# A change to a kernel

A Trainium2 kernel in raw Bass. Each change is traced through the code before it is run; then its result is given, and at the end why.

## The inputs

From the reference program:

~~~python
kernel_name = 'mk_seq_preln_d1_jaxref_r8_11cc29'
~~~

The reference program's inputs, by name, type and shape:

~~~text
L0_attn_x: float32 [4, 256, 512]
L0_attn_in_proj_w: float32 [18560, 512]
L0_attn_conv_w: float32 [10240, 1, 4]
L0_attn_conv_b: float32 [10240]
L0_attn_dt_bias: float32 [128]
L0_attn_A_log: float32 [128]
L0_attn_D: float32 [128]
L0_attn_norm_w: float32 [8192]
L0_attn_out_proj_w: float32 [512, 8192]
L0_ffn_w1: float32 [1792, 512]
L0_ffn_w1_scale: float32 [14, 4]
L0_ffn_w3: float32 [1792, 512]
L0_ffn_w3_scale: float32 [14, 4]
L0_ffn_w2: float32 [512, 1792]
L0_ffn_w2_scale: float32 [4, 14]
~~~

## The kernel

This version passes the check below. Parts that the changes do not touch are left out, as marked.

~~~python
from contextlib import ExitStack
import concourse.bass as bass
from concourse import mybir
F32 = mybir.dt.float32
F32R = mybir.dt.float32r
BF16 = mybir.dt.bfloat16
ALU = mybir.AluOpType
ACT = mybir.ActivationFunctionType
AX = mybir.AxisListType.X
P = 128
B, S, HID = 4, 256, 512
H, HD, N, G, K = 128, 64, 128, 8, 4
INTER = H * HD
TOK = B * S
HALF = TOK // 2
TT = TOK // P
KD = HID // P
TILES = INTER // P
TPG = TILES // G
PAR = K + 3
FF = 1792
FC = 256
NFC = FF // FC
# ... lines 24 to 31 stand in the diff
    def at(self, g, j, n):
        return g * (TPG * self.step + self.win) + j * self.step + (self.start + n)
    def window(self, g, n):
# ... lines 35 to 51 stand in the diff
    with eng.Fori(0, (NFC - 3) // 2) as p:
        chunk(2 * p + 1, 1, True, False)
        chunk(2 * p + 2, 0, True, False)
# ... lines 55 to 62 stand in the diff
        def sem(name):
            return ctx.enter_context(nc.semaphore(name))
        xhi = sb("xhi", [P, KD, TOK], F32R)
        xlo = sb("xlo", [P, KD, TOK], F32R)
        gated = sb("gated", [P, TPG, TOK])
        resid = sb("resid", [P, TT, HID])
# ... lines 69 to 74 left out
        g_hi = sb("g_hi", [P, 2, 4, P], F32R)
        g_lo = sb("g_lo", [P, 2, 4, P], F32R)
        v = sb("v", [P, 2, HALF])
        hs = sb("hs", [P, 2, TOK])
        gate = sb("gate", [P, 2, TOK])
# ... lines 80 to 90 stand in the diff
        dt = sb("dt", [P, TT, H])
        ident = sb("ident", [P, P])
        upto = sb("upto", [P, P])
        ones = sb("ones", [P, 1])
        par_sb = sb("par_sb", [P, TILES, PAR])
# ... lines 96 to 101 left out
        qs = sb("qs", [P, 2, 4])
        qr = sb("qr", [P, 2, 4])
        flat = gated[:, :, :].rearrange("p a f -> p (a f)")
        xn = flat[:, 0:2 * HID].rearrange("p (a f) -> p a f", a=2)
        pre = [flat[:, i * TOK:(i + 1) * TOK] for i in range(TPG)]
# ... lines 107 to 114 stand in the diff
        s1_sb, s3_sb, s2_sb = [xdt[:, i, 0:NFC * 8].rearrange("p (c n k) -> p c n k", c=NFC, n=2) for i in range(3)]
        up_hi = [w_hi[:, :, :, :].rearrange("p a b f -> p (a b) f"), wo_hi[:, 0:4, :]]
        up_lo = [w_lo[:, :, :, :].rearrange("p a b f -> p (a b) f"), wo_lo[:, 0:4, :]]
# ... lines 118 to 122 left out
            return up[par_].rearrange("p k (w f) -> p w k f", w=2)[:, w, :, :]
        ht_hi = g_hi[:, :, 0:2, :]
        ht_lo = g_lo[:, :, 0:2, :]
# ... lines 126 to 136 stand in the diff
        s_x = [sem(f"x{t}_loaded") for t in range(TT)]
        s_par = sem("params_loaded")
# ... lines 139 to 144 stand in the diff
        s_dve = sem("vector_chain")
        s_mv = sem("moments")
        s_held_a = sem("held_scalar")
# ... lines 148 to 156 left out
        s_ln = sem("softplus_log")
        s_expa = sem("exp_a_log")
        s_halved = sem("taps_halved")
# ... lines 160 to 170 stand in the diff
        ready = Tally(sem("proj_ready"), 8, 4, 4)
        taken = Tally(sem("proj_taken"), 8, 4, 4)
        tap = Tally(sem("tap_done"), 6, 2, 4)
        convs = Tally(sem("conv_inner"), 12, 4, 8)
        tanh = Tally(sem("tanh_done"), 8, 4, 4)
# ... lines 176 to 185 stand in the diff
        sacc = Tally(sem("squares_added"), 2, 2)
        woraw = Tally(sem("wo_raw_loaded"), 0, 16)
        woscaled = Tally(sem("wo_scaled"), 0, 1)
        wohi = Tally(sem("wo_upper"), 0, 1)
        wolo = Tally(sem("wo_lower"), 1, 1)
        varr = Tally(sem("var_ready"), 0, 0, 1)
        rdone = Tally(sem("rms_done"), 0, 0, 1)
        rroot = Tally(sem("rms_root"), 0, 0, 1)
        zeroed = Tally(sem("squares_zeroed"), 1, 0, 1)
        ghi = Tally(sem("g_upper"), 1, 0, 16)
        glo = Tally(sem("g_lower"), 2, 0, 16)
        gused = Tally(sem("g_used"), 2, 0, 16)
        oadded = Tally(sem("out_added"), 2, 0, TT)
        cbr = Tally(sem("cb_ready"), 1, 0, 1)
        cbd = Tally(sem("cb_done"), 3, 0, 3)
# ... lines 201 to 213 left out
        block = ctx.enter_context(nc.Block())
        def halves(t, h):
            return t[:, h * HALF:(h + 1) * HALF]
# ... lines 217 to 221 left out
        def _(sp):
            for t in range(0, TT, 2):
                sp.dma_start(resid[:, t, :], x[t * P:(t + 1) * P, :]).then_inc(s_x[t], 16)
            sp.dma_start(wdt_raw, wdt).then_inc(s_wdt, 16)
            sp.dma_start(bias_bc, dt_bias.partition_broadcast(P)).then_inc(s_par, 16)
            def load_pair(n, before):
                for i in range(2):
                    if before is not None:
                        sp.wait_ge(split.sem, before + (i - 1))
# ... lines 231 to 264 stand in the diff
            over_tiles(sp, step, window)
            sp.wait_ge(yready.sem, yready.window(G - 1, 0))
            sp.wait_ge(mdone.sem, mdone.window(G - 1, 0))
            def load_ffn(c, first):
                for w, src in enumerate((w1, w3, w2)):
                    if not first:
                        sp.wait_ge(f_hid, 3 * c + w - 2)
                        sp.wait_ge(f_lod, 3 * c + w - 2)
                    sp.dma_start(f_raw[w], src[c, :, :].rearrange("p (k f) -> p k f", k=f_raw[w].shape[1]))\
                        .then_inc(f_ld[w], 16)
            sp.dma_start(s1_sb[:, :, :, :], s1.partition_broadcast(P)).then_inc(s_ffs, 16)
            sp.dma_start(s3_sb[:, :, :, :], s3.partition_broadcast(P)).then_inc(s_ffs, 16)
            sp.dma_start(s2_sb[:, :, :, :], s2.partition_broadcast(P)).then_inc(s_ffs, 16)
# ... lines 278 to 285 left out
        def _(pool):
            e = nc.gpsimd
            pool.sem_inc(gdone.sem, 2)
            pool.sem_inc(sacc.sem, 2)
            pool.sem_inc(glo.sem, 2)
            pool.sem_inc(wolo.sem, 1)
            e.memset(ident[:, :], 0.0).then_inc(s_const, 1)
            e.memset(upto[:, :], 1.0).then_inc(s_const, 1)
            e.memset(after, 1.0).then_inc(s_const, 1)
            e.memset(minus_half[:, :], -0.5).then_inc(s_const, 1)
            pool.wait_ge(s_const, 4)
            e.affine_select(out=ident[:, :], in_=ident[:, :], compare_op=ALU.not_equal, fill=1.0,
                            base=0, pattern=[[-1, P]], channel_multiplier=1).then_inc(s_const, 1)
            e.affine_select(out=upto[:, :], in_=upto[:, :], compare_op=ALU.is_ge, fill=0.0,
# ... lines 300 to 305 stand in the diff
                cols = slice(first, first + count)
                e.tensor_scalar(rstd[:, cols], mv[:, cols, 1:2].rearrange("p t a -> p (t a)"), EPS, None, ALU.add)\
                    .then_inc(n["var"], 1)
                pool.wait_ge(n["var"], at)
                e.tensor_tensor(rstd[:, cols], rstd[:, cols], minus_half[:, cols], ALU.pow).then_inc(n["rstd"], 1)
# ... lines 311 to 316 left out
            def split_piece(slot, i, parts):
                pool.wait_ge(upper.sem, parts + (i + 1))
                e.tensor_tensor(w_lo[:, slot, i, :], w_raw[:, i, :],
                                w_hi[:, slot, i, :].bitcast(F32), ALU.subtract).then_inc(split.sem, 1)
            def split_pair(slot, parts):
                for i in range(2):
# ... lines 323 to 330 stand in the diff
                e.tensor_tensor(wo_lo[:, bass.ds(j, 1), :].rearrange("p a f -> p (a f)"), wo_raw[:, :],
                                wo_hi[:, bass.ds(j, 1), :].rearrange("p a f -> p (a f)").bitcast(F32),
                                ALU.subtract).then_inc(wolo.sem, 1)
                pool.wait_ge(ghi.sem, ghi.at(g, 0, 0))
                pool.wait_ge(glo.sem, glo.at(g, 0, 0))
                for h in range(2):
                    pool.wait_ge(ysum.sem, ysum.at(g, j, h + 1))
                    pool.wait_ge(taken.sem, taken.at(g, j, 0))
                    e.tensor_tensor(gated[:, bass.ds(j, 1), h * HALF:(h + 1) * HALF],
                                    hs[:, par_:par_ + 1, h * HALF:(h + 1) * HALF],
                                    gate[:, par_:par_ + 1, h * HALF:(h + 1) * HALF], ALU.mult)\
                        .then_inc(gdone.sem, 1)
                pool.wait_ge(zeroed.sem, zeroed.at(g, 0, 0))
                for h in range(2):
                    if nxt:
                        pool.wait_ge(gdone.sem, gdone.at(g, j, h + 1))
                        pool.wait_ge(sacc.sem, sacc.at(g, j, h))
                        pool.sem_inc(s_held_p)
                        one = gated[:, bass.ds(j, 1), h * HALF:(h + 1) * HALF].rearrange("p a f -> p (a f)")
                        e.tensor_tensor(sq[:, :], one, one, ALU.mult).then_inc(sqs.sem, 1)
                    pool.wait_ge(sqs.sem, sqs.at(g, j, h + 1))
                    e.tensor_tensor(halves(sqacc, h), halves(sqacc, h), sq[:, :], ALU.add)\
                        .then_inc(sacc.sem, 1)
# ... lines 354 to 405 left out
        def _(act):
# ... lines 407 to 432 left out
            def tap3(h, weights, nready, vfree, banks=proj):
                act.wait_ge(ready.sem, nready)
                if vfree is not None:
                    act.wait_ge(silu.sem, vfree)
                act.wait_ge(s_halved, 2)
                act.sem_inc(s_held_a)
                e.activation(v[:, h, :], banks[h][:, :], ACT.Identity, bias=weights(K), scale=weights(K - 1))\
                    .then_inc(tap.sem, 1)
            def tile_weights(t):
                return lambda k: par_sb[:, bass.ds(t, 1), k:k + 1].rearrange("p a b -> p (a b)")
            def bc_weights(g, i):
                return lambda k: parbc_sb[:, bass.ds(g, 1), i, k:k + 1].rearrange("p a b -> p (a b)")
            def hs_tanh(dst, h, ntaken):
                act.wait_ge(taken.sem, ntaken)
                e.activation(halves(dst, h), v[:, h, :], ACT.Tanh).then_inc(tanh.sem, 1)
            def gate_tanh(dst, h, nready):
                act.wait_ge(ready.sem, nready)
                e.activation(halves(dst, h), proj[h][:, :], ACT.Tanh, scale=0.5).then_inc(tanh.sem, 1)
# ... lines 451 to 455 left out
            e.activation(dte, dte, ACT.Exp, scale=-1.0).then_inc(s_exp, 1)
# ... lines 457 to 459 left out
            e.activation(dtl, dtu, ACT.Ln).then_inc(s_ln, 1)
# ... lines 461 to 464 left out
            tap3(0, w, 3, 1, bc_banks[0][1])
            tap3(1, w, 4, 2, bc_banks[0][1])
            hs_tanh(bc[:, 1, :], 0, 3)
            hs_tanh(bc[:, 1, :], 1, 4)
# ... lines 469 to 490 stand in the diff
            gate_tanh(gate[:, 0, :], 1, 8)
            def bc_tile(g, i, r0, k0, s0):
                w = bc_weights(g, i)
                for h in range(2):
# ... lines 495 to 555 stand in the diff
                        act.wait_ge(sacc.sem, sacc.at(g, j, h))
                        e.activation(sq[:, :], gated[:, bass.ds(j, 1), h * HALF:(h + 1) * HALF]
                                     .rearrange("p a f -> p (a f)"), ACT.Square).then_inc(sqs.sem, 1)
            def window(g, nxt):
                def g_upper(i):
                    t, kk = i // 2, i % 2
                    if i == 0:
                        act.wait_ge(gdone.sem, gdone.window(g, 0))
                    act.wait_ge(gused.sem, gused.window(g, i - 1))
                    act.wait_ge(glo.sem, glo.window(g, i - 1))
                    e.copy(g_hi[:, kk, :, :], gated[:, 4 * kk:4 * kk + 4, t * P:(t + 1) * P]).then_inc(ghi.sem, 1)
                if nxt:
                    act.wait_ge(yready.sem, yready.window(g, 0))
                    bc_tile(g + 1, 0, ready.window(g, 0), taken.window(g, 0), silu.window(g, 0))
                g_upper(0)
                g_upper(1)
                if nxt:
# ... lines 573 to 582 stand in the diff
                        if i in (6, 10):
                            weights_upper(0, 0, i // 8)
                        if i >= 7 and i % 2:
# ... lines 586 to 588 left out
            def weights_upper(c, par_, w):
                act.wait_ge(f_deq, 3 * c + w + 1)
                e.copy(f_split(up_hi, down_hi, par_, w), f_raw[w]).then_inc(f_hid, 1)
            over_tiles(act, step, window)
            act.wait_ge(gused.sem, gused.window(G - 1, 2 * TT))
            act.wait_ge(glo.sem, glo.window(G - 1, 16))
# ... lines 595 to 619 left out
        @block.tensor
        def _(pe):
            e = nc.tensor
            def three(o, hi_l, lo_l, hi_r, lo_r, first, last):
                e.matmul(o, hi_l, hi_r, start=first, stop=False)
# ... lines 625 to 631 stand in the diff
            def turn_x(n, t, src):
                pe.wait_ge(n["x"], t + 1)
                ring = 2 if n is n2 else 4
                if t >= ring:
                    pe.wait_ge(n["lower"], t - ring + 1)
                for k in range(KD):
                    mm = e.transpose(turned_to(n, t)[:, k * P:(k + 1) * P], src[:, k * P:(k + 1) * P], ident[:, :])
                mm.then_inc(n["turned"], 1)
            pe.wait_ge(s_const, 7)
# ... lines 641 to 643 left out
            for h in range(2):
                pe.wait_ge(n1["lower"], TT // 2 * (h + 1))
                for k in range(KD):
                    mm = three(ybank[h][:, :], wo_hi[:, 0, k * P:(k + 1) * P], wo_lo[:, 0, k * P:(k + 1) * P],
# ... lines 648 to 650 left out
            def project(slot, piece, h, nsplit, nfree, banks=proj):
# ... lines 652 to 654 left out
                for k in range(KD):
                    mm = three(banks[h][:, :], w_hi[:, slot, piece, k * P:(k + 1) * P],
# ... lines 657 to 665 left out
            for h in range(2):
                pe.wait_ge(s_dtc, h + 1)
                for c in range(TT // 2):
                    first = h * HALF + c * P
                    mm = e.transpose(dt_turned[h][:, c * P:(c + 1) * P], dt_heads[:, first:first + P], ident[:, :])
# ... lines 671 to 674 left out
            for c in range(TT):
                mm = e.matmul(ybank[c // 4][:, (c % 4) * P:(c % 4 + 1) * P], dta[:, c * P:(c + 1) * P],
                              upto[:, :], start=True, stop=True)
            mm.then_inc(s_cum, 1)
            for b in range(B):
                mm = e.matmul(misc[:, b * P:(b + 1) * P], after, dta[:, 2 * b * P:(2 * b + 1) * P],
                              start=True, stop=True)
            mm.then_inc(s_cum, 1)
            for n in range(CUM_AFTER + 1, 8):
                first_unit(n)
            def cbs(nsilu):
                pe.wait_ge(silu.sem, nsilu)
                for b in range(B):
                    first, second = 2 * b * P, (2 * b + 1) * P
                    cols = slice(b * P, (b + 1) * P)
                    e.matmul(diff[0][:, cols], bc[:, 0, first:first + P], bc[:, 1, first:first + P], start=True, stop=True)
# ... lines 691 to 746 stand in the diff
                        if n == 2:
# ... lines 748 to 754 stand in the diff
                mm.then_inc(varr.sem, 1)
                pe.wait_ge(wolo.sem, wolo.window(g, 0))
                pe.wait_ge(ysum.sem, ysum.window(g, 0))
                for i in range(16):
                    t, kk = i // 2, i % 2
                    pe.wait_ge(glo.sem, glo.window(g, i + 1))
                    if kk == 0 and t >= 2:
                        pe.wait_ge(oadded.sem, oadded.window(g, t - 1))
                    for k in range(4):
                        first, last = kk == 0 and k == 0, kk == 1 and k == 3
# ... lines 765 to 768 left out
                        mm = e.matmul(o, g_lo[:, kk, k, :], wo_hi[:, kt, :], start=False, stop=last)
# ... lines 770 to 776 left out
            def gate_up(c, par_, t, first):
# ... lines 778 to 781 left out
                for k in range(KD):
                    mm = three(proj[t % 2][:, :],
# ... lines 784 to 787 left out
            def down(c, par_, t):
# ... lines 789 to 791 left out
                for k in range(2):
                    mm = three(ybank[t % 2][:, :], ht_hi[:, t % 2, k, :], ht_lo[:, t % 2, k, :],
# ... lines 794 to 796 left out
            def chunk(c, par_, nxt, first):
                for t in range(TT):
# ... lines 799 to 813 left out
                    for k in range(2):
                        mm = e.transpose(diff[t % 2][:, k * P:(k + 1) * P], fh[:, 2 + t % 2, k * P:(k + 1) * P], ident[:, :])
                    mm.then_inc(f_tr, 1)
# ... lines 817 to 819 left out
        @block.vector
        def _(dve):
            e = nc.vector
            links = [0]
            def link(ins):
# ... lines 825 to 831 stand in the diff
            dve.sem_inc(f_h, 2)
            dve.sem_inc(f_htl, 2)
            dve.sem_inc(f_acc, 2)
# ... lines 835 to 840 left out
            def x_lower(n, t):
                dve.wait_ge(n["upper"], t + 1)
                cols = slice(t * P, (t + 1) * P)
                e.tensor_tensor(xlo[:, :, cols], turned_to(n, t)[:, :].rearrange("p (k f) -> p k f", k=KD),
                                xhi[:, :, cols].bitcast(F32), ALU.subtract).then_inc(n["lower"], 1)
# ... lines 846 to 861 left out
            def conv_rest(h, weights, ntap, nconv, between=(), banks=proj):
                dve.wait_ge(tap.sem, ntap)
                dst, src = per_batch(v[:, h, :]), per_batch(banks[h][:, :])
                for d in range(1, K):
                    if d > 1:
                        dve.wait_ge(convs.sem, nconv + (d - 1))
                    e.scalar_tensor_tensor(dst[:, :, d:S], src[:, :, 0:S - d], weights(K - 1 - d),
                                           dst[:, :, d:S], ALU.mult, ALU.add)\
                        .then_inc(taken.sem if d == K - 1 else convs.sem, 1)
                    if d <= len(between):
                        between[d - 1]()
            def tile_weights(t):
                return lambda k: par_sb[:, bass.ds(t, 1), k:k + 1].rearrange("p a b -> p (a b)")
# ... lines 875 to 880 left out
            def gate_silu(dst, h, ntanh):
                dve.wait_ge(tanh.sem, ntanh)
                e.scalar_tensor_tensor(halves(dst, h), halves(dst, h), 1.0, proj[h][:, :], ALU.add, ALU.mult)\
                    .then_inc(taken.sem, 1)
# ... lines 885 to 920 left out
            w = tile_weights(0)
            conv_rest(0, w, 5, 8, banks=diff)
            conv_rest(1, w, 6, 10, banks=diff)
            for h in range(2):
                hs_silu(hs[:, 0, :], h, h + 5)
# ... lines 926 to 987 stand in the diff
                        bc_tile(g + 1, i, tap.window(g, 0), convs.window(g, 0), tanh.window(g, 0),
                                bc_banks[1][i])
                dve.wait_ge(varr.sem, varr.window(g, 1))
                e.tensor_scalar(rg[:, :], misc[:, 0:TT], 1.0 / (TPG * P), 4.0 * EPS, ALU.mult, ALU.add)\
# ... lines 992 to 994 left out
                for t in range(TT):
                    dve.wait_ge(gused.sem, gused.window(g, 2 * t + 2))
                    dve.wait_ge(oadded.sem, oadded.window(g, t - 1))
                    e.scalar_tensor_tensor(resid[:, t, :], ybank[t % 2][:, :], rg[:, t:t + 1], resid[:, t, :],
# ... lines 999 to 1007 stand in the diff
                        if t == 0:
                            dve.wait_ge(gdone.sem, gdone.window(g, 0))
# ... lines 1010 to 1028 left out
            def requantise(dst, src, t, blocks):
                for n in range(blocks):
                    cols = slice(n * QB, (n + 1) * QB)
                    ins = e.tensor_scalar(dst[:, cols], src[:, cols], qr[:, t % 2, n:n + 1], qs[:, t % 2, n:n + 1],
# ... lines 1033 to 1086 left out
    gate, hs, bm, cm = w[:TILES], w[TILES:2 * TILES], w[2 * TILES:2 * TILES + G], w[2 * TILES + G:2 * TILES + 2 * G]
# ... lines 1088 to 1119 left out
~~~

## The check

Each version is built for the chip and then run in the instruction-level simulator with its race detector on. The run must end, and the outputs must be finite and agree with the reference within bounds. A version can fail by a data race, a semaphore race, a deadlock, NaN or inf, wrong values, a read of memory that it has not written, or a refusal by the build. The simulator fills memory that was never written with NaN and refuses most reads of bytes that still belong to an earlier tile.

## Change 1, to the kernel above

~~~diff
--- before.py
+++ after.py
@@ -24,8 +24,8 @@
 QB = 128
 FP8_MAX = 448.0
 EPS = 1e-5
-UNITS = 4
-NB = 3 * B
+OWN, PAST = 2, 2
+PARTS = 3
 class Tally:
     def __init__(self, sem, start, step, window=0):
         self.sem, self.start, self.step, self.win = sem, start, step, window
@@ -35,17 +35,15 @@
         return g * (TPG * self.step + self.win) + (TPG * self.step + self.start + n)
 def over_tiles(eng, step, window):
     with eng.Fori(0, G - 1) as g:
-        with eng.Fori(0, TPG // 2 - 1) as p:
-            step(g, 2 * p, 0, True, True, True)
-            step(g, 2 * p + 1, 1, True, True, True)
-        step(g, TPG - 2, 0, True, True, True)
-        step(g, TPG - 1, 1, True, True, False)
+        with eng.Fori(0, TPG // 2) as p:
+            step(g, 2 * p, 0, True, True)
+            step(g, 2 * p + 1, 1, True, True)
         window(g, True)
     with eng.Fori(0, TPG // 2 - 1) as p:
-        step(G - 1, 2 * p, 0, True, True, True)
-        step(G - 1, 2 * p + 1, 1, True, True, True)
-    step(G - 1, TPG - 2, 0, True, False, True)
-    step(G - 1, TPG - 1, 1, False, False, False)
+        step(G - 1, 2 * p, 0, True, True)
+        step(G - 1, 2 * p + 1, 1, True, True)
+    step(G - 1, TPG - 2, 0, True, False)
+    step(G - 1, TPG - 1, 1, False, False)
     window(G - 1, False)
 def over_chunks(eng, chunk):
     chunk(0, 0, True, True)
@@ -55,8 +53,8 @@
     chunk(NFC - 2, 1, True, False)
     chunk(NFC - 1, 0, False, False)
 def mamba_ffn(nc, x, win, wdt, par, parbc, dt_bias, a_log, wout, w1, w3, w2, s1, s3, s2, out):
-    sums = nc.dram_tensor("sums", (H, TOK), F32, kind="Internal").ap()
-    offsets = nc.dram_tensor("offsets", (P, TILES, 2 * NB), F32, kind="Internal").ap()
+    rows = nc.dram_tensor("rows", (H, 2, PARTS, B, P), BF16, kind="Internal").ap()
+    faded = nc.dram_tensor("faded", (H, HALF), F32, kind="Internal").ap()
     with ExitStack() as ctx:
         def sb(name, shape, dt=F32):
             return ctx.enter_context(nc.sbuf_tensor(name, shape, dt))
@@ -80,11 +78,11 @@
         xdt = sb("xdt", [P, TT, P])
         M = sb("M", [P, 6, HALF])
         bc = M[:, 0:4, :].rearrange("p (a u) f -> p a (u f)", a=2)
-        M_own = [M[:, a:a + 2, :].rearrange("p a f -> p (a f)") for a in (0, 4)]
-        M_past = [M[:, 2, :], M[:, 3, :]]
         cb = sb("cb", [P, 3, HALF])
-        row = sb("row", [P, 2, TOK])
-        offset = sb("offset", [P, 2, 2 * NB])
+        row_r = sb("row_r", [P, 2, HALF], BF16)
+        row_l = sb("row_l", [P, 2, P], BF16)
+        fade_l = sb("fade_l", [P, 2, HALF])
+        fade_s = sb("fade_s", [P, H, B])
         sq = sb("sq", [P, HALF])
         after, bias_bc, nega_bc = [sq[:, i * P:(i + 1) * P] for i in range(3)]
         sqacc = sb("sqacc", [P, TOK])
@@ -107,8 +105,9 @@
         dtv, dte, dtu, dtl, dtq, dta = pre[1:7]
         wdt_raw = pre[7][:, 0:HID]
         dt_heads = xdt[:, :, :].rearrange("p t f -> p (t f)")
-        acum = dtv
-        offset_all = flat[:, 4 * TOK:4 * TOK + TILES * 2 * NB]
+        acum, rem = dtv, dtu
+        parts = flat[:, 4 * TOK:6 * TOK].bitcast(BF16)[:, 0:PARTS * TOK].rearrange("p (k f) -> p k f", k=PARTS)
+        faded_sb = pre[7][:, HALF:TOK]
         f_pair = M[:, 0:4, :].rearrange("p k (w f) -> p w k f", w=2)
         f_raw = [f_pair[:, 0, :, :], f_pair[:, 1, :, :], cb[:, 0:2, :]]
         fh = flat[:, 3 * TOK:4 * TOK].rearrange("p (a f) -> p a f", a=4)
@@ -126,11 +125,10 @@
         def bank(name):
             return ctx.enter_context(nc.psum_tensor(name, [P, HALF], F32))
         proj = [bank("proj0"), bank("proj1")]
-        own = ctx.enter_context(nc.psum_tensor("own", [P, 2 * HALF], F32))
-        diff = [own[:, 0:HALF], own[:, HALF:2 * HALF]]
+        decay = [ctx.enter_context(nc.psum_tensor(f"decay{z}", [P, 2 * HALF], F32)) for z in range(2)]
+        diff = [decay[0][:, 0:HALF], decay[0][:, HALF:2 * HALF]]
         ybank = [bank("y0"), bank("y1")]
-        trb = bank("trb")
-        misc = bank("misc")
+        misc, trb = decay[1][:, 0:HALF], decay[1][:, HALF:2 * HALF]
         xbank = proj + diff
         nbank = [trb, misc]
         bc_banks = ((diff, proj), (proj, diff))
@@ -139,6 +137,7 @@
         s_wdt = sem("wdt_loaded")
         s_ffs = sem("ffn_scales_loaded")
         s_const = sem("consts_made")
+        s_marks = sem("batch_marks_copied")
         s_wdt_split = sem("wdt_split")
         n1 = {k: sem(f"norm1_{k}") for k in ("var", "rstd", "x", "turned", "upper", "lower")}
         n2 = {k: sem(f"norm2_{k}") for k in ("var", "rstd", "x", "turned", "upper", "lower")}
@@ -160,11 +159,15 @@
         s_dta = sem("dt_times_a")
         s_cum = sem("cumulative_sums")
         s_cumread = sem("cumulative_sums_read")
-        s_offt = sem("offsets_transposed")
-        s_off = sem("offsets_copied")
+        s_part = [sem(f"exact_part{k}") for k in range(PARTS)]
+        s_rest = [sem(f"rest_of_parts{k}") for k in range(2)]
+        s_fade_s = sem("fade_of_s_made")
+        s_fade_l = sem("fade_of_l_made")
         s_rows = sem("rows_stored")
         s_raw = [sem("w_raw0_loaded"), sem("w_raw1_loaded")]
-        s_row = [sem("row_head0_loaded"), sem("row_head1_loaded")]
+        s_rowq = [sem("rows_even_loaded"), sem("rows_odd_loaded")]
+        s_fade = sem("fade_of_l_loaded")
+        s_faded = sem("fade_of_l_stored")
         s_out = sem("out_stored")
         split = Tally(sem("w_split"), 6, 2, 2)
         upper = Tally(sem("w_upper"), 6, 2, 2)
@@ -176,10 +179,11 @@
         silu = Tally(sem("silu_done"), 6, 2, 4)
         turned = Tally(sem("hs_transposed"), 0, 2)
         xdts = Tally(sem("xdt_done"), 1, 2)
-        dbound = Tally(sem("diff_bounded"), 0, 2)
-        edone = Tally(sem("exp_done"), 0, UNITS)
-        mdone = Tally(sem("decay_done"), 2, UNITS)
-        yready = Tally(sem("y_ready"), 1, 2)
+        dready = Tally(sem("diff_ready"), 0, OWN)
+        dbound = Tally(sem("diff_bounded"), 0, OWN)
+        edone = Tally(sem("exp_done"), 0, OWN)
+        mdone = Tally(sem("decay_done"), 0, PAST + OWN)
+        yready = Tally(sem("y_ready"), 0, 2)
         ysum = Tally(sem("y_summed"), 2, 2)
         gdone = Tally(sem("gated_done"), 2, 2)
         sqs = Tally(sem("squares_done"), 0, 2)
@@ -231,34 +235,45 @@
                     sp.dma_start(w_raw[:, i, :], win[n, i, :, :]).then_inc(s_raw[i], 16)
             for k, n in enumerate((1, 0, 2)):
                 load_pair(n, 2 * k if k else None)
-            def load_row(t, head):
-                sp.dma_start(row[:, head, :],
-                             sums[bass.ds(2 * t + head, 1), :].rearrange("a f -> (a f)").partition_broadcast(P))\
-                    .then_inc(s_row[head], 16)
-            def load_offset(t, par_):
-                sp.dma_start(offset[:, par_, :], offsets[:, bass.ds(t, 1), :].rearrange("p a k -> p (a k)"))\
-                    .then_inc(s_row[0], 16)
-            for h in range(2):
-                sp.wait_ge(s_cumread, h + 1)
-                sp.dma_start(halves(sums, h), halves(acum, h)).then_inc(s_rows, 16)
-            sp.wait_ge(s_rows, 32)
-            load_row(0, 0)
-            load_row(0, 1)
-            sp.wait_ge(s_off, 6)
-            sp.dma_start(offsets.rearrange("p t k -> p (t k)"), offset_all).then_inc(s_rows, 16)
-            sp.wait_ge(s_rows, 48)
-            def step(g, j, par_, nxt, nxt2, ahead):
+            def load_rows(t, par_):
+                for z in range(2):
+                    for head in range(2):
+                        first = 32 * (2 * z + head)
+                        src = rows[bass.ds(2 * t + head, 1), z, :, :, :]
+                        sp.dma_start(row_r[first:first + PARTS, par_, :], src.rearrange("a k b l -> (a k) (b l)"))\
+                            .then_inc(s_rowq[par_], 16)
+                        sp.dma_start(row_l[first + PARTS:first + PARTS + PARTS * B, par_, :],
+                                     src.rearrange("a k b l -> (a k b) l")).then_inc(s_rowq[par_], 16)
+            def load_fade(t):
+                for head in range(2):
+                    sp.dma_start(fade_l[:, head, :], faded[bass.ds(2 * t + head, 1), :]
+                                 .rearrange("a f -> (a f)").partition_broadcast(P)).then_inc(s_fade, 16)
+            sp.wait_ge(s_const, 12)
+            for q in range(1, 4):
+                sp.dma_start(row_r[32 * q + PARTS:32 * q + PARTS + PARTS * B, :, :],
+                             row_r[PARTS:PARTS + PARTS * B, :, :]).then_inc(s_marks, 16)
+            sp.wait_ge(s_fade_l, 2)
+            sp.dma_start(faded, faded_sb).then_inc(s_faded, 16)
+            for k in range(PARTS):
+                sp.wait_ge(s_part[k], 1)
+                for z in range(2):
+                    sp.dma_start(rows[:, z, k, :, :],
+                                 parts[:, k, :].rearrange("h (b z l) -> h z b l", b=B, z=2)[:, z, :, :])\
+                        .then_inc(s_rows, 16)
+            sp.wait_ge(s_faded, 16)
+            load_fade(0)
+            sp.wait_ge(s_rows, 32 * PARTS)
+            load_rows(0, 0)
+            def step(g, j, par_, nxt, nxt2):
                 sp.wait_ge(wolo.sem, wolo.at(g, j, 0))
                 sp.dma_start(wo_raw[:, :], wout[TPG * g + j, :, :]).then_inc(woraw.sem, 16)
                 if nxt:
-                    sp.wait_ge(edone.sem, edone.at(g, j, 2))
-                    load_offset(TPG * g + j + 1, 1 - par_)
-                    load_row(TPG * g + j + 1, 0)
+                    sp.wait_ge(dready.sem, dready.at(g, j, 0))
+                    load_rows(TPG * g + j + 1, 1 - par_)
+                    sp.wait_ge(mdone.sem, mdone.at(g, j, PAST))
+                    load_fade(TPG * g + j + 1)
                 if nxt2:
                     load_pair(9 * g + j + 3, split.at(g, j, 0))
-                if nxt:
-                    sp.wait_ge(edone.sem, edone.at(g, j, 4))
-                    load_row(TPG * g + j + 1, 1)
             def window(g, nxt):
                 if nxt:
                     load_pair(9 * g + 11, split.window(g, 0))
@@ -300,6 +315,13 @@
                             base=0, pattern=[[1, P]], channel_multiplier=-1).then_inc(s_const, 1)
             e.affine_select(out=after, in_=after, compare_op=ALU.is_gt, fill=0.0,
                             base=0, pattern=[[-1, P]], channel_multiplier=1).then_inc(s_const, 1)
+            e.memset(row_r[0:PARTS + PARTS * B, :, :], 0.0).then_inc(s_const, 1)
+            e.memset(row_l[:, :, :], 1.0).then_inc(s_const, 1)
+            columns = row_r[0:PARTS + PARTS * B, :, :].rearrange("p a (b f) -> p a b f", b=B)
+            for k in range(PARTS):
+                pool.wait_ge(s_const, 9 + k)
+                e.affine_select(out=columns, in_=columns, compare_op=ALU.not_equal, fill=-1.0, base=-PARTS - B * k,
+                                pattern=[[0, 2], [-1, B], [0, P]], channel_multiplier=1).then_inc(s_const, 1)
             e.memset(ones[:, :], 1.0).then_inc(s_const, 1)
             def roots(n, nmv, at, first, count):
                 pool.wait_ge(s_mv, nmv)
@@ -323,8 +345,13 @@
                     split_piece(slot, i, parts)
             split_pair(1, 0)
             split_pair(0, 2)
+            pool.wait_ge(s_part[0], 1)
+            e.tensor_tensor(rem, acum, parts[:, 0, :], ALU.subtract).then_inc(s_rest[0], 1)
+            pool.wait_ge(s_rest[0], 1)
+            pool.wait_ge(s_part[1], 1)
+            e.tensor_tensor(parts[:, 2, :], rem, parts[:, 1, :], ALU.subtract).then_inc(s_part[2], 1)
             split_pair(1, 4)
-            def step(g, j, par_, nxt, nxt2, ahead):
+            def step(g, j, par_, nxt, nxt2):
                 if nxt2:
                     split_pair(par_, split.at(g, j, 0))
                 pool.wait_ge(wohi.sem, wohi.at(g, j, 1))
@@ -469,22 +496,22 @@
             act.wait_ge(s_cum, 1)
             for h in range(2):
                 e.copy(halves(acum, h), ybank[h][:, :]).then_inc(s_cumread, 1)
-            def keep_offsets(i, src):
-                src = src[:, :].rearrange("p (c f) -> p c f", c=B)
-                blocks = slice(i * B, (i + 1) * B)
-                e.copy(offset[:, 0, :].rearrange("p (h k) -> p k h", k=NB)[:, blocks, :], src[:, :, 0:2])\
-                    .then_inc(s_off, 1)
-                e.copy(offset_all.rearrange("p (h k) -> p k h", k=NB)[:, blocks, :], src).then_inc(s_off, 1)
+            act.wait_ge(s_cumread, 2)
+            e.copy(parts[:, 0, :], acum).then_inc(s_part[0], 1)
+            for h in range(2):
+                e.activation(faded_sb[:, h * 2 * P:(h + 1) * 2 * P].rearrange("p (b l) -> p b l", b=2),
+                             ybank[h][:, :].rearrange("p (b z l) -> p z b l", b=2, z=2)[:, 1, :, :], ACT.Exp)\
+                    .then_inc(s_fade_l, 1)
             act.wait_ge(s_cum, 2)
-            keep_offsets(2, misc)
+            e.activation(fade_s[:, :, :].rearrange("p h b -> p b h"),
+                         misc[:, :].rearrange("p (b h) -> p b h", b=B), ACT.Exp).then_inc(s_fade_s, 1)
             w = tile_weights(0)
             tap3(0, w, 5, 3, diff)
+            act.wait_ge(s_rest[0], 1)
+            e.copy(parts[:, 1, :], rem).then_inc(s_part[1], 1)
             tap3(1, w, 6, 4, diff)
             hs_tanh(hs[:, 0, :], 0, 5)
             hs_tanh(hs[:, 0, :], 1, 6)
-            for i in range(2):
-                act.wait_ge(s_offt, i + 1)
-                keep_offsets(i, (trb, ybank[0])[i])
             act.wait_ge(ready.sem, 4)
             upper_pair(1, 2)
             gate_tanh(gate[:, 0, :], 0, 7)
@@ -495,61 +522,40 @@
                     tap3(h, w, r0 + 2 * i + h + 1, s0 + 2 * i + h - 1, bc_banks[1][i])
                 for h in range(2):
                     hs_tanh(bc[:, i, :], h, k0 + 2 * i + h + 1)
-            def decay_own(g, j, par_, head):
-                act.wait_ge(s_row[head], (16 * TPG * (2 - head)) * g + (32 - 16 * head) * j + 16)
-                act.wait_ge(mdone.sem, mdone.at(g, j, 2 * head - 1))
-                for z in range(2):
-                    for b in range(B):
-                        block = 2 * b + z
-                        at = head * NB + block
-                        ins = e.activation(diff[z][:, b * P:(b + 1) * P], row[:, head, block * P:(block + 1) * P],
-                                           ACT.Relu, scale=-1.0, bias=offset[:, par_, at:at + 1])
-                ins.then_inc(dbound.sem, 1)
-                act.wait_ge(dbound.sem, dbound.at(g, j, head + 1))
-                e.activation(own[:, :], own[:, :], ACT.Exp, scale=-1.0).then_inc(edone.sem, 1)
-            def decay_past(g, j, par_, head):
-                act.wait_ge(mdone.sem, mdone.at(g, j, 2 * head))
-                for b in range(B):
-                    block = 2 * b + 1
-                    at = head * NB + 2 * B + b
-                    ins = e.activation(misc[:, b * P:(b + 1) * P], row[:, head, block * P:(block + 1) * P],
-                                       ACT.Exp, bias=offset[:, par_, at:at + 1])
-                ins.then_inc(edone.sem, 1)
-            act.wait_ge(s_off, 6)
-            act.wait_ge(cbd.sem, cbd.at(0, 0, 0))
-            decay_own(0, 0, 0, 0)
-            decay_past(0, 0, 0, 0)
-            def step(g, j, par_, nxt, nxt2, ahead):
-                decay_own(g, j, par_, 1)
-                decay_past(g, j, par_, 1)
+            def step(g, j, par_, nxt, nxt2):
+                def bounded(z):
+                    act.wait_ge(dready.sem, dready.at(g, j, z + 1))
+                    e.activation(decay[z][:, :], decay[z][:, :], ACT.Relu, scale=-1.0).then_inc(dbound.sem, 1)
+                def exponential(z):
+                    act.wait_ge(dbound.sem, dbound.at(g, j, z + 1))
+                    e.activation(decay[z][:, :], decay[z][:, :], ACT.Exp, scale=-1.0).then_inc(edone.sem, 1)
+                bounded(0)
+                bounded(1)
+                exponential(0)
                 w = tile_weights(TPG * g + j + 1)
                 if nxt:
                     tap3(0, w, ready.at(g, j, 1), silu.at(g, j, -1))
+                exponential(1)
+                if nxt:
+                    tap3(1, w, ready.at(g, j, 2), silu.at(g, j, 0))
+                    act.wait_ge(gdone.sem, gdone.at(g, j, 0))
+                    hs_tanh(hs[:, 1 - par_, :], 0, taken.at(g, j, 1))
                 if nxt2:
                     act.wait_ge(ready.sem, ready.at(g, j, 0))
                     upper_pair(par_, 9 * g + j + 3)
                 if nxt:
-                    tap3(1, w, ready.at(g, j, 2), silu.at(g, j, 0))
-                    act.wait_ge(gdone.sem, gdone.at(g, j, 0))
-                    hs_tanh(hs[:, 1 - par_, :], 0, taken.at(g, j, 1))
-                if ahead:
-                    decay_own(g, j + 1, 1 - par_, 0)
-                if nxt:
                     hs_tanh(hs[:, 1 - par_, :], 1, taken.at(g, j, 2))
-                if ahead:
-                    decay_past(g, j + 1, 1 - par_, 0)
-                if nxt:
                     gate_tanh(gate[:, 1 - par_, :], 0, ready.at(g, j, 3))
                 act.wait_ge(woraw.sem, woraw.at(g, j, 16))
                 act.wait_ge(gused.sem, gused.at(g, 0, 0))
                 e.activation(wo_raw[:, :], wo_raw[:, :], ACT.Copy,
                              scale=par_sb[:, bass.ds(TPG * g + j, 1), K + 2:K + 3].rearrange("p a b -> p (a b)"))\
                     .then_inc(woscaled.sem, 1)
+                if nxt:
+                    gate_tanh(gate[:, 1 - par_, :], 1, ready.at(g, j, 4))
                 act.wait_ge(woscaled.sem, woscaled.at(g, j, 1))
                 e.copy(wo_hi[:, bass.ds(j, 1), :].rearrange("p a f -> p (a f)"), wo_raw[:, :])\
                     .then_inc(wohi.sem, 1)
-                if nxt:
-                    gate_tanh(gate[:, 1 - par_, :], 1, ready.at(g, j, 4))
                 if not nxt:
                     for h in range(2):
                         act.wait_ge(gdone.sem, gdone.at(g, j, h + 1))
@@ -573,10 +579,6 @@
                     bc_tile(g + 1, 1, ready.window(g, 0), taken.window(g, 0), silu.window(g, 0))
                 for i in range(2, 16):
                     g_upper(i)
-                    if i == 12 and nxt:
-                        act.wait_ge(cbd.sem, cbd.at(g + 1, 0, 0))
-                        decay_own(g + 1, 0, 0, 0)
-                        decay_past(g + 1, 0, 0, 0)
                     if i == 7 and nxt:
                         upper_pair(1, 9 * g + 11)
                     if not nxt:
@@ -625,7 +627,6 @@
                 e.matmul(o, hi_l, lo_r, start=False, stop=False)
                 return e.matmul(o, lo_l, hi_r, start=False, stop=last)
             CUM_AFTER = 5
-            pe.sem_inc(yready.sem, 1)
             pe.sem_inc(gused.sem, 2)
             pe.sem_inc(f_tr, 2)
             pe.sem_inc(f_y, 2)
@@ -691,56 +692,60 @@
                     e.matmul(diff[1][:, cols], bc[:, 0, first:first + P], bc[:, 1, second:second + P], start=True, stop=True)
                     mm = e.matmul(misc[:, cols], bc[:, 0, second:second + P], bc[:, 1, second:second + P], start=True, stop=True)
                 mm.then_inc(cbr.sem, 1)
+            pe.wait_ge(taken.sem, 6)
+            pe.wait_ge(s_fade_s, 1)
+            cbs(4)
             pe.wait_ge(s_cumread, 2)
-            for i in range(2):
-                for c in range(B):
-                    first = (i * B + c) * P
-                    mm = e.transpose((trb, ybank[0])[i][:, c * P:(c + 1) * P], acum[:, first:first + P], ident[:, :])
-                mm.then_inc(s_offt, 1)
-            pe.wait_ge(taken.sem, 6)
-            pe.wait_ge(s_off, 2)
-            cbs(4)
-            pe.wait_ge(s_off, 6)
-            def step(g, j, par_, nxt, nxt2, ahead):
+            pe.wait_ge(s_fade_l, 2)
+            pe.wait_ge(s_marks, 48)
+            pe.wait_ge(s_const, 12)
+            def step(g, j, par_, nxt, nxt2):
                 t = hs[:, par_, :]
                 def turn(h):
                     pe.wait_ge(silu.sem, silu.at(g, j, h - 1) if par_ else silu.at(g, j, 0))
-                    pe.wait_ge(xdts.sem, xdts.at(g, j, h))
+                    pe.wait_ge(ysum.sem, ysum.at(g, j, h - 1))
+                    pe.wait_ge(oadded.sem, oadded.at(g, 0, 0))
                     for c in range(4):
-                        mm = e.transpose(trb[:, c * P:(c + 1) * P],
+                        mm = e.transpose(ybank[h][:, c * P:(c + 1) * P],
                                          t[:, h * HALF + c * P:h * HALF + (c + 1) * P], ident[:, :])
                     mm.then_inc(turned.sem, 1)
+                def exponents():
+                    pe.wait_ge(mdone.sem, mdone.at(g, j, 0))
+                    pe.wait_ge(s_rowq[par_], (TPG * 64) * g + 64 * j + (128 - 64 * par_))
+                    pe.wait_ge(cbd.sem, cbd.at(g, 0, 0))
+                    for z in range(2):
+                        for head in range(2):
+                            first = 32 * (2 * z + head)
+                            mm = e.matmul(decay[z][:, head * HALF:(head + 1) * HALF],
+                                          row_l[first:first + PARTS + PARTS * B, par_, :],
+                                          row_r[first:first + PARTS + PARTS * B, par_, :], start=True, stop=True)
+                        mm.then_inc(dready.sem, 1)
                 def unit(n):
                     project(1 - par_, n // 2, n % 2, split.at(g, j, n // 2 - 1), taken.at(g, j, n - 1))
                 def y():
-                    pe.wait_ge(mdone.sem, mdone.at(g, j, 4))
+                    pe.wait_ge(mdone.sem, mdone.at(g, j, PAST + OWN))
                     pe.wait_ge(xdts.sem, xdts.at(g, j, 2))
-                    pe.wait_ge(ysum.sem, ysum.at(g, j, 0))
-                    pe.wait_ge(oadded.sem, oadded.at(g, 0, 0))
                     for b in range(B):
                         cols = slice(b * P, (b + 1) * P)
-                        after_own = slice(HALF + b * P, HALF + (b + 1) * P)
-                        for z, part in ((0, 0), (1, 0), (1, 1)):
+                        for z, part, slot in ((0, 0, 0), (1, 0, 4), (1, 1, 2)):
                             for head in range(2):
-                                weights = M_past[head][:, cols] if z > part else \
-                                    M_own[head][:, after_own if z else cols]
                                 mm = e.matmul(
                                     ybank[b // 2][head * HD:(head + 1) * HD,
                                                   (b % 2) * S + z * P:(b % 2) * S + (z + 1) * P],
-                                    xdt[:, 2 * b + part, head * HD:(head + 1) * HD], weights,
+                                    xdt[:, 2 * b + part, head * HD:(head + 1) * HD], M[:, slot + head, cols],
                                     start=(part == 0), stop=(part == z))
                         if b % 2:
                             mm.then_inc(yready.sem, 1)
+                exponents()
+                if nxt:
+                    unit(0)
                 turn(0)
-                if nxt:
-                    unit(0)
                 turn(1)
                 if nxt:
                     unit(1)
-                y()
-                if nxt:
                     unit(2)
                     unit(3)
+                y()
             def window(g, nxt):
                 if nxt:
                     for n in range(4):
@@ -748,7 +753,7 @@
                             pe.wait_ge(mdone.sem, mdone.window(g, 0))
                         project(1, n // 2, n % 2, split.window(g, n // 2 - 1), taken.window(g, min(n - 1, 0)),
                                 bc_banks[1][n // 2])
-                pe.wait_ge(s_const, 8)
+                pe.wait_ge(s_const, 13)
                 pe.wait_ge(sacc.sem, sacc.window(g, 0))
                 for t in range(TT):
                     mm = e.matmul(misc[:, t:t + 1], sqacc[:, t * P:(t + 1) * P], ones[:, :], start=True, stop=True)
@@ -825,7 +830,6 @@
                 ins.then_inc(s_dve, 1)
                 links[0] += 1
                 dve.wait_ge(s_dve, links[0])
-            dve.sem_inc(mdone.sem, 2)
             dve.sem_inc(xdts.sem, 1)
             dve.sem_inc(ysum.sem, 2)
             dve.sem_inc(oadded.sem, 2)
@@ -926,62 +930,63 @@
             def cbs_kept(ncb):
                 dve.wait_ge(cbr.sem, ncb)
                 mask = upto[:, :].unsqueeze(1).broadcast_to([P, B, P])
-                for slot, src in ((0, diff[0]), (1, misc), (2, diff[1])):
-                    if slot == 2:
-                        ins = e.tensor_copy(cb[:, slot, :], src[:, :])
+                for kind, src in enumerate((diff[0], diff[1], misc)):
+                    if kind == 1:
+                        ins = e.tensor_copy(cb[:, kind, :], src[:, :])
                     else:
-                        ins = e.tensor_tensor(cb[:, slot, :].rearrange("p (b f) -> p b f", b=B),
+                        ins = e.tensor_tensor(cb[:, kind, :].rearrange("p (b f) -> p b f", b=B),
                                               src[:, :].rearrange("p (b f) -> p b f", b=B), mask, ALU.mult)
                     ins.then_inc(cbd.sem, 1)
             cbs_kept(1)
-            def weigh_own(g, j, head):
-                dve.wait_ge(edone.sem, edone.at(g, j, 2 * head + 1))
-                if head == 0:
-                    dve.wait_ge(cbd.sem, cbd.at(g, 0, 0))
-                    dve.wait_ge(yready.sem, yready.at(g, j, 0))
-                e.tensor_tensor(M_own[head], own[:, :], cb[:, 0:2, :].rearrange("p a f -> p (a f)"), ALU.mult)\
-                    .then_inc(mdone.sem, 1)
-            def weigh_past(g, j, head):
-                dve.wait_ge(edone.sem, edone.at(g, j, 2 * head + 2))
-                e.tensor_tensor(M_past[head], misc[:, :], cb[:, 2, :], ALU.mult).then_inc(mdone.sem, 1)
-            weigh_own(0, 0, 0)
-            weigh_past(0, 0, 0)
             gate_silu(gate[:, 0, :], 0, 7)
             gate_silu(gate[:, 0, :], 1, 8)
-            def step(g, j, par_, nxt, nxt2, ahead):
+            dve.wait_ge(s_fade_s, 1)
+            def step(g, j, par_, nxt, nxt2):
                 t = TPG * g + j
                 y = hs[:, par_, :]
                 def times_dt(h):
                     dve.wait_ge(turned.sem, turned.at(g, j, h + 1))
-                    if h == 0:
-                        dve.wait_ge(yready.sem, yready.at(g, j, 0))
-                    src = trb[:, :].rearrange("p (c a f) -> p c a f", c=4, a=2)
+                    dve.wait_ge(yready.sem, yready.at(g, j, 0))
+                    src = ybank[h][:, :].rearrange("p (c a f) -> p c a f", c=4, a=2)
                     dst = xdt[:, 4 * h:4 * h + 4, :].rearrange("p c (a f) -> p c a f", a=2)
                     scale = dt[:, 4 * h:4 * h + 4, bass.ds(2 * t, 2)].unsqueeze(3).broadcast_to([P, 4, 2, HD])
                     e.tensor_tensor(dst, src, scale, ALU.mult).then_inc(xdts.sem, 1)
+                def weigh_past(head):
+                    dve.wait_ge(s_fade, (32 * TPG) * g + 32 * j + 16 * head + 16)
+                    dve.wait_ge(cbd.sem, cbd.at(g, 0, 0))
+                    dve.wait_ge(yready.sem, yready.at(g, j, 0))
+                    for b in range(B):
+                        cols = slice(b * P, (b + 1) * P)
+                        ins = e.scalar_tensor_tensor(
+                            M[:, 4 + head, cols], fade_l[:, head, cols],
+                            fade_s[:, bass.ds(2 * t + head, 1), b:b + 1].rearrange("p a b -> p (a b)"),
+                            cb[:, 1, cols], ALU.mult, ALU.mult)
+                    ins.then_inc(mdone.sem, 1)
+                def weigh_own(z):
+                    dve.wait_ge(edone.sem, edone.at(g, j, z + 1))
+                    e.tensor_tensor(M[:, 2 * z:2 * z + 2, :], decay[z][:, :].rearrange("p (a f) -> p a f", a=2),
+                                    cb[:, 2 * z:2 * z + 1, :].broadcast_to([P, 2, HALF]), ALU.mult)\
+                        .then_inc(mdone.sem, 1)
                 w = tile_weights(t + 1)
+                weigh_past(0)
+                weigh_past(1)
+                weigh_own(0)
                 times_dt(0)
-                weigh_own(g, j, 1)
                 times_dt(1)
-                weigh_past(g, j, 1)
-                if nxt:
-                    conv_rest(0, w, tap.at(g, j, 1), convs.at(g, j, 0))
+                if nxt:
+                    conv_rest(0, w, tap.at(g, j, 1), convs.at(g, j, 0), (lambda: weigh_own(1),))
                     conv_rest(1, w, tap.at(g, j, 2), convs.at(g, j, 2),
                               (lambda: hs_silu(hs[:, 1 - par_, :], 0, tanh.at(g, j, 1)),))
-                if ahead:
-                    weigh_own(g, j + 1, 0)
-                if nxt:
                     hs_silu(hs[:, 1 - par_, :], 1, tanh.at(g, j, 2))
                     gate_silu(gate[:, 1 - par_, :], 0, tanh.at(g, j, 3))
-                if ahead:
-                    weigh_past(g, j + 1, 0)
-                skip = tile_weights(t)
+                    gate_silu(gate[:, 1 - par_, :], 1, tanh.at(g, j, 4))
+                else:
+                    weigh_own(1)
+                own = tile_weights(t)
                 for h in range(2):
                     dve.wait_ge(yready.sem, yready.at(g, j, h + 1))
-                    e.scalar_tensor_tensor(halves(y, h), halves(y, h), skip(K + 1), ybank[h][:, :],
+                    e.scalar_tensor_tensor(halves(y, h), halves(y, h), own(K + 1), ybank[h][:, :],
                                            ALU.mult, ALU.add).then_inc(ysum.sem, 1)
-                if nxt:
-                    gate_silu(gate[:, 1 - par_, :], 1, tanh.at(g, j, 4))
             def window(g, nxt):
                 if nxt:
                     for i in range(2):
@@ -999,9 +1004,6 @@
                                            ALU.mult, ALU.add).then_inc(oadded.sem, 1)
                     if t == 3 and nxt:
                         cbs_kept(cbr.window(g, 1))
-                    if t == 6 and nxt:
-                        weigh_own(g + 1, 0, 0)
-                        weigh_past(g + 1, 0, 0)
                     if not nxt:
                         dve.wait_ge(oadded.sem, oadded.window(g, t + 1))
                         moments(t)
~~~

### Trace

1. The diff, in order.
- Constants: `UNITS` and `NB` go; `OWN, PAST = 2, 2` and `PARTS = 3` come in. `over_tiles` drops `ahead`.
- DRAM: `rows` (bf16) and `faded` replace `sums` and `offsets`. SBUF: `row_r`, `row_l`, `fade_l`, `fade_s` replace `row`, `offset`. Views `rem`, `parts`, `faded_sb` lie on `flat`.
- PSUM: `decay[0]`, `decay[1]` have two banks each; `misc` and `trb` become halves of `decay[1]`.
- Semaphores: `s_marks`, `s_part`, `s_rest`, `s_fade_s`, `s_fade_l`, `s_rowq`, `s_fade`, `s_faded`, `dready`; the `mdone` and `yready` starts become 0.
- SP: `load_rows`, `load_fade`, marks copies. Pool: row constants and residuals.
- ACT: parts and fades up front, then `bounded` and `exponential` in the step.
- PE: `exponents`, `turn` into `ybank`, `y` last. DVE: `weigh_past`, `weigh_own(z)`, gate order.

2. Constant counts. Four memsets and three selects give 7. The `row_r` and `row_l` memsets give 9, three selects give 12, and `ones` gives 13. The select waits are 9, 10, 11; SP and PE wait for 12; the window waits for 13. All agree. The fill sits where p - 3 - 4k - b = 0, so partition 3+4k+b holds -1 in column block b. That matches `"a k b l -> (a k b) l"` in `row_l`.

3. The exponent product. K is 15 and `row_l` partitions first..first+2 keep 1.0, so the result is the sum of parts at l minus the sum of parts at s. `Relu` with scale -1, then `Exp` with scale -1, gives exp(min(a_l - a_s, 0)), and the `cb` mask removes l < s. Three bf16 parts carry about 24 bits. The operands start at partitions 0, 32, 64, 96, which are legal row tiles. Could two row tiles write one bank together? The four outputs are `decay[z][:, head*HALF:...]`, four distinct banks, so no.

4. Space. PSUM is 2 + 4 + 2 = 8 banks. SBUF removes 8192 + 192 = 8384 bytes and adds 2048 + 512 + 4096 + 2048 = 8704, a growth of 320 bytes.

5. Aliases. `parts` covers floats 4*TOK to 5.5*TOK, exactly the span of the old `offset_all` (64*24 = 1536 floats). `acum` is `pre[1]`, `rem` is `pre[3]`, `dta` is `pre[6]`. `faded_sb` is the upper half of `pre[7]`, beside `wdt_raw`. The lines that last read `dtl` and `dtq` are left out. `parts[0]` is written after `s_cum` 1, which follows the matmuls that read `dta`.

6. Rows through DRAM. Six stores are waited in full: `s_rows` at 32*3 = 96. One `load_rows` is 8 DMAs, 128 increments. The PE wait is 512g + 64j + 128 - 64par_: j=0 gives 128, j=1 gives 128 on the odd semaphore, j=2 gives 256, j=7 gives 512, and g=1, j=0 gives 640. Can two batches share one semaphore in flight? The load for t+1 waits `dready.at(g, j, 0)`, so tile t-1, the previous user of that parity, has been awaited and multiplied. Only tile t can still be in flight, on the other semaphore. This is ordered, and each wait takes a full batch.

7. Marks. Three DMAs fill partitions 32q+3..32q+14, waited in full at 48. `load_rows` writes `row_r` only at 32q..32q+2, so the writes are disjoint.

8. PSUM reuse at start. `cbs(4)` writes `misc` after `s_fade_s` 1, and `diff` after `taken` 6. `ybank` is rewritten by `turn` after `s_cumread` 2 and `s_fade_l` 2. `exponents` waits `cbd.at(g, 0, 0)` = 3, so the `cb` copies have left `diff` and `misc`.

9. Steady state. `turn(0)` at j waits `ysum` 2j+1 within a group, the previous half 0 sum; `turn(1)` waits 2j+2. `y()` waits `xdts.at(g, j, 2)` = 2j+3 with the initial 1, so both `ybank` reads are over. `M` slots 4 and 5 are written after `yready.at(g, j, 0)`; slots 0..3 follow on the same queue. `weigh_own(z)` follows `edone` z+1, and the next `exponents` waits `mdone` 4(j+1).

10. Deadlock. PE order is exponents, unit 0, turn 0, turn 1, units 1 to 3, y. ACT issues exponential(0), tap 0, exponential(1), tap 1. DVE needs `edone` 1, `turned` 2, tap 1, `edone` 2, tap 2. Unit 1 needs the previous step's `taken`; unit 2 needs conv 0, unit 3 conv 1. DVE takes `gate_silu(…,1)` before `ysum`, and it needs unit 3, which does not need `ysum`. No cycle appears.

11. The past decay: `load_fade` issues two DMAs with no wait between them, head 0 then head 1, both `.then_inc(s_fade, 16)`. `weigh_past(head)` waits 256g + 32j + 16*head + 16. At g=0, j=0, head 0 the wait is 16 while both DMAs can be in flight and 32 increments are due. Does anything make those 16 belong to head 0?

12. SP waits nothing between the two issues, and the common queue is no completion order. The Trainium skill's "DMA: Bandwidth & Descriptors" says that the engines of a DMA finish independently, completion is not FIFO per issuing engine, and two DMAs in flight on one semaphore can satisfy an intermediate wait with the later one's early increments. So 16 can be, say, 12 from head 0 and 4 from head 1, while `fade_l[:, 0, :]` is partly unwritten. A middle trip, j=3, waits 112 where 96 are earlier and 32 are due; the last tile repeats the pattern. The head 1 wait takes the whole pair and is sound.

13. Could another DVE wait cover head 0? Before it, in step 0, stand `s_fade_s`, `cbd` and `yready`, none of which depends on `s_fade`. PE's `s_rowq` wait concerns other DMAs. Nothing closes it. The removed code kept heads on `s_row[0]` and `s_row[1]` and waited each in full.

14. The reload is sound in itself: `load_fade(t+1)` waits `mdone.at(g, j, PAST)`, after both heads were read.

15. Weighing. The arithmetic, banks, row counts and engine order hold. The one fault is the partial wait on `s_fade`, present from the first tile. It is a wait that increments of two different DMAs can meet; the stale read of `fade_l` is its consequence and possible on some schedules only. The forecast is a semaphore race, with some chance that the checker treats the two DMAs of one queue as ordered.

Verdict before the run: it fails with a semaphore race (chance of passing: 21 in 100).

### Result

The version failed with a semaphore race.

~~~text
SemaphoreRace: DVE (I-7876) waits for semaphore $156 fade_of_l_loaded >= 16, which can be met by SP (I-84) (incremented it to 16) and also by SP (I-85) (incremented it to 32): on hardware the wait may pass after either.
~~~

## Trying a fix

Steps 11 and 12 found this fault. I-84 and I-85 are the head 0 and head 1 copies of `load_fade(0)`; the DVE wait for 16 on `fade_of_l_loaded` is that of `weigh_past(0)`. The repair makes it await the whole pair; SP's reload wait already separates pairs.

~~~diff
--- before.py
+++ after.py
@@ -953,5 +953,5 @@
                     e.tensor_tensor(dst, src, scale, ALU.mult).then_inc(xdts.sem, 1)
                 def weigh_past(head):
-                    dve.wait_ge(s_fade, (32 * TPG) * g + 32 * j + 16 * head + 16)
+                    dve.wait_ge(s_fade, (32 * TPG) * g + 32 * j + 32)
                     dve.wait_ge(cbd.sem, cbd.at(g, 0, 0))
                     dve.wait_ge(yready.sem, yready.at(g, j, 0))
~~~

Both heads now wait for 32 times the number of tiles loaded. The next pair is issued only after `mdone` shows both past products done, so no later increment can fill this count. SP issues head 1 without a wait after head 0, so no deadlock can arise. The main risk is a second fault that the first one hid, perhaps in the shared `decay[1]` banks or the views on `flat`, whose users are partly left out. Chance of passing: 73 in 100.

The patched version passed the check.

The run confirms that waiting for the pair's full total removes the race, and that no second fault stops the check; the patched version was not run on a chip. It cures the fault but adds more order than needed: the head 0 product now also waits for head 1's load, which it does not read. No other printed wait shows this slip.

## Why change 1 failed

A threshold below the total due from DMAs in flight on one semaphore names none of them, by the rule in the Trainium skill's "DMA: Bandwidth & Descriptors". Before the change each row load was awaited in full on its own head's semaphore, for head 0 together with the offsets.

A chip could be harmed too: `fade_l[:, 0, :]` could be read partly stale, or unwritten at the first tile. The page reports such stale partitions on trn2; this kernel on a chip was not run.

The trace in hindsight. Steps 11 and 12 decided it. Step 13 rightly found that, in step 0, no other DVE wait before the head 0 read depends on `s_fade`.

Step 5 is false in "`s_cum` 1, which follows the matmuls that read `dta`": it follows only those into `ybank`; those into `misc` also read `dta` and end at 2. It is harmless, since `parts` covers `pre[4]` and half of `pre[5]`, and `dta` is `pre[6]`.

The result settles the doubt in step 15 whether the checker treats these two DMAs of one queue as ordered for this wait: it does not. Step 5 left the last readers of `dtl` and `dtq` open, as those lines are left out; the patched version leaves them untouched and passes in the simulator.

To carry over. When a change loads several pieces by DMAs that share one semaphore and can be in flight together, check each wait against the total due from all of them: only a wait for the full total is sound, so a consumer that waits per piece needs a semaphore per piece, or an issuer that starts each piece only after the full count of the pieces before it has arrived.
